# A change to a kernel

A Trainium2 kernel in Tile for eight cores. Each change is traced through the code before it is run; then its result is given, and at the end why.

## The inputs

From the reference program:

~~~python
kernel_name = 'mk_xattn_seq_d2_seqx_r2_f21963'
~~~

The reference program's inputs, by name, type and shape, before any split over the cores:

~~~text
x: bfloat16 [4, 1024, 512]
ctx_1024: bfloat16 [4, 1024, 512]
L0_xattn_Wq: bfloat16 [512, 512]
L0_xattn_bq: bfloat16 [512]
L0_xattn_Wk: bfloat16 [512, 512]
L0_xattn_bk: bfloat16 [512]
L0_xattn_Wv: bfloat16 [512, 512]
L0_xattn_bv: bfloat16 [512]
L0_xattn_Wo: bfloat16 [512, 512]
L0_xattn_bo: bfloat16 [512]
L0_xattn_gamma: bfloat16 [512]
L0_xattn_beta: bfloat16 [512]
L1_xattn_gamma: bfloat16 [512]
L1_xattn_beta: bfloat16 [512]
~~~

## The kernel

This version passes the check below.

~~~python
from concourse import bass, mybir
from concourse.masks import make_identity
from concourse.replica_groups import get_cc_xor_peer_info
BF = mybir.dt.bfloat16
FH = mybir.dt.float16
F32 = mybir.dt.float32
AF = mybir.ActivationFunctionType
ALU = mybir.AluOpType
ET = mybir.EngineType
SCALE = 1.0 / (32.0 ** 0.5)
def input_shard_spec():
    tok = (("core_a", "core_b"), "hbm", None)
    return {"x": tok, "ctx_1024": tok}
def kernel(tc, ins, outs):
    nc = tc.nc
    out = outs[0].rearrange("b s d -> (b s) d")
    out_r = out.rearrange("(r t p) d -> p r t d", r=8, p=128)
    x_in = ins["x"].rearrange("o (t p) d -> p (o t) d", p=128)
    c_in = ins["ctx_1024"].rearrange("o (t p) d -> p (o t) d", p=128)
    W = {k: ins["L0_xattn_W" + k].rearrange("(t p) d -> p t d", p=128) for k in "qkvo"}
    with (
        tc.sbuf_pool(name="cst", bufs=1) as cst,
        tc.sbuf_pool(name="pp", bufs=12) as pp,
        tc.sbuf_pool(name="yp", bufs=4) as yp,
        tc.sbuf_pool(name="pq", bufs=4) as pq,
        tc.sbuf_pool(name="wk", bufs=2) as wk,
        tc.psum_pool(name="ps_s", bufs=3) as ps_s,
        tc.psum_pool(name="ps_o", bufs=1) as ps_o,
        tc.psum_pool(name="ps_m", bufs=1) as ps_m,
    ):
        def c(shape, dt, name):
            return cst.tile(shape, dt, name=name)
        xn = c([128, 4, 512], BF, "xn")
        cn = c([128, 4, 512], BF, "cn")
        wn = {k: c([128, 4, 512], BF, "wn" + k) for k in "qkvo"}
        wT = {k: c([128, 4, 512], BF, "wT" + k) for k in "qkvo"}
        xT = c([128, 4, 512], BF, "xT")
        cT = c([128, 4, 512], BF, "cT")
        QT = [c([128, 512], FH, f"QT{i}") for i in range(4)]
        KA = [c([128, 512], FH, f"KA{i}") for i in range(4)]
        KB = [c([128, 512], FH, f"KB{i}") for i in range(4)]
        V0 = c([128, 4 * 528 + 16], BF, "V0")
        V1 = c([128, 4 * 528 + 16], BF, "V1")
        KV0 = c([128, 4, 512], BF, "KV0")
        KV1 = c([128, 2, 512], BF, "KV1")
        KV2 = c([128, 2, 512], BF, "KV2")
        ks0 = c([128, 512], F32, "ks0")
        ks1 = c([128, 512], F32, "ks1")
        bqk = c([8, 128], BF, "bqk")
        bT = c([128, 8], F32, "bT")
        rows = {n: c([128, 512], BF, "r_" + n) for n in ("bv", "bo", "g0", "b0", "g1", "b1")}
        xb = c([128, 4, 512], F32, "xb")
        ident = c([128, 128], BF, "ident")
        idh = c([128, 128], FH, "idh")
        ones = c([128, 128], BF, "ones")
        avg = c([128, 128], BF, "avg")
        ek = c([128, 4, 512], F32, "ek")
        khi = c([128, 4, 512], BF, "khi")
        khl = c([128, 2, 512], BF, "khl")
        fin = c([128, 4, 512], BF, "fin")
        gat = [c([128, 7, 512], BF, f"gat{i}") for i in range(4)]
        eps = c([128, 1], F32, "eps")
        mhalf = c([128, 1], F32, "mhalf")
        OT = c([128, 4, 4, 128], FH, "OT")
        coll = tc.collective(replica_groups=[list(range(8))],
                             shared_outs=[k[:] for k in KB] + [V1[:], KV1[:], KV2[:], ks1[:]] + [g[:] for g in gat],
                             sems=11)
        with coll as cc, tc.manual_schedule(engines={ET.PE, ET.Activation, ET.DVE, ET.Pool, ET.SP}):
            s_k0, s_k, s_v, s_kv, s_k2, s_k3, s_kvb = cc.sems[0:7]
            s_out = cc.sems[7:11]
            sp, ac = nc.sync.dma_start, nc.scalar.dma_start
            sp(out=wn["k"][:, 0:1, :], in_=W["k"][:, 0:1, :])
            ac(out=cn[:, 0:2, :], in_=c_in[:, 0:2, :])
            sp(out=wn["q"][:, 0:1, :], in_=W["q"][:, 0:1, :])
            ac(out=bqk[0:4, :], in_=ins["L0_xattn_bq"].rearrange("(a p) -> a p", p=128))
            ac(out=bqk[4:8, :], in_=ins["L0_xattn_bk"].rearrange("(a p) -> a p", p=128))
            sp(out=xn[:, 0:2, :], in_=x_in[:, 0:2, :])
            sp(out=cn[:, 2:4, :], in_=c_in[:, 2:4, :])
            sp(out=wn["v"][:], in_=W["v"])
            sp(out=xn[:, 2:4, :], in_=x_in[:, 2:4, :])
            sp(out=rows["bv"][:], in_=ins["L0_xattn_bv"][:].partition_broadcast(128))
            sp(out=wn["k"][:, 1:4, :], in_=W["k"][:, 1:4, :])
            sp(out=wn["q"][:, 1:4, :], in_=W["q"][:, 1:4, :])
            sp(out=wn["o"][:], in_=W["o"])
            for n, k in (("bo", "L0_xattn_bo"), ("g0", "L0_xattn_gamma"), ("b0", "L0_xattn_beta"),
                         ("g1", "L1_xattn_gamma"), ("b1", "L1_xattn_beta")):
                sp(out=rows[n][:], in_=ins[k][:].partition_broadcast(128))
            make_identity(nc, ident[:])
            nc.gpsimd.tensor_scalar(out=idh[:], in0=ident[:], scalar1=1.0, scalar2=0.0, op0=ALU.mult, op1=ALU.add)
            nc.gpsimd.memset(ones[:], 1.0)
            nc.gpsimd.memset(avg[:], 1.0 / 128)
            V0v = V0[:, 0:2112].rearrange("p (k h d) -> p k h d", k=4, d=33)
            nc.gpsimd.memset(V0v[:, :, :, 32:33], 1.0)
            nc.gpsimd.memset(V0[:, 2112:2128], 0.0)
            nc.gpsimd.memset(eps[:], 1e-5)
            nc.gpsimd.memset(mhalf[:], -0.5)
            pools = {"s": ps_s, "o": ps_o, "m": ps_m}
            def copy(e, o, i):
                (nc.vector.tensor_copy if e == "v" else nc.scalar.copy)(o, i)
            def trans(dst, src, t0, t1, e, pl="m"):
                n = (t1 - t0) * 128
                p = pools[pl].tile([128, 4, n], BF, name="tr", tag=pl)
                for t in range(t0, t1):
                    for dc in range(4):
                        nc.tensor.transpose(p[:, dc, (t - t0) * 128:(t - t0 + 1) * 128],
                                            src[:, t, dc * 128:(dc + 1) * 128], ident[:])
                copy(e, dst[:, :, t0 * 128:t1 * 128], p[:])
            def projT(dst, w, src, hg, c0, c1, e, pl="m"):
                bcol = hg + (4 if w == "k" else 0)
                p = pools[pl].tile([128, c1 - c0], F32, name="pj", tag=pl)
                for dc in range(4):
                    nc.tensor.matmul(p[:], lhsT=wT[w][:, dc, hg * 128:(hg + 1) * 128],
                                     rhs=src[:, dc, c0:c1], start=dc == 0, stop=dc == 3)
                if e == "v":
                    nc.vector.tensor_scalar(out=dst[hg][:, c0:c1], in0=p[:], scalar1=bT[:, bcol:bcol + 1],
                                            scalar2=None, op0=ALU.add)
                else:
                    nc.scalar.activation(out=dst[hg][:, c0:c1], in_=p[:], func=AF.Identity,
                                         bias=bT[:, bcol:bcol + 1], scale=1.0)
            def projV(kt, pl):
                p = pools[pl].tile([128, 512], F32, name="pv", tag=pl)
                for dc in range(4):
                    nc.tensor.matmul(p[:], lhsT=cT[:, dc, kt * 128:(kt + 1) * 128], rhs=wT["v"][:, dc, :],
                                     start=dc == 0, stop=dc == 3)
                nc.vector.tensor_tensor(out=V0v[:, kt, :, 0:32], in0=p[:].rearrange("p (h d) -> p h d", d=32),
                                        in1=rows["bv"][:].rearrange("p (h d) -> p h d", d=32), op=ALU.add)
            def pair_send(sem, pairs):
                for arm in tc.SwitchCoreId([ET.Pool], n=256):
                    peer = get_cc_xor_peer_info(arm.logical, 1, node_id_4=arm.node_id_4)
                    for dst, src in pairs:
                        cc.remote_dma(dst, src, remote_sem=sem, pid=peer.peer_pid,
                                      routing_id=peer.peer_routing_id, dma_engine_mask=peer.peer_dma_mask)
                cc.wait_inc(sem, 16 * len(pairs), acquire=[d for d, _ in pairs])
            def kv(dc):
                p = ps_m.tile([128, 512], F32, name="pkv", tag="m")
                for kt in range(4):
                    nc.tensor.matmul(p[:], lhsT=khi[:, kt, dc * 128:(dc + 1) * 128], rhs=cn[:, kt, :],
                                     start=kt == 0, stop=kt == 3)
                nc.vector.tensor_copy(KV0[:, dc, :], p[:])
            def ksum():
                p = ps_m.tile([128, 512], F32, name="pks", tag="m")
                for i in range(2):
                    nc.tensor.matmul(p[:], lhsT=ones[:], rhs=khl[:, i, :], start=i == 0, stop=i == 1)
                nc.vector.tensor_copy(ks0[:], p[:])
            def kvsend_a():
                pair_send(s_kv, [(KV1[:, 0:2], KV0[:, 0:2])])
            def kvsum_a():
                nc.gpsimd.tensor_tensor(out=KV0[:, 0:2], in0=KV0[:, 0:2], in1=KV1[:, 0:2], op=ALU.add)
            def kvsend_b():
                pair_send(s_kvb, [(KV2[:], KV0[:, 2:4]), (ks1[:], ks0[:])])
            def kvsum_b():
                nc.gpsimd.tensor_tensor(out=ks0[:], in0=ks0[:], in1=ks1[:], op=ALU.add)
                nc.gpsimd.tensor_tensor(out=KV0[:, 2:4], in0=KV0[:, 2:4], in1=KV2[:], op=ALU.add)
            def kphi_e(t0, t1):
                nc.scalar.activation(out=ek[:, t0:t1], in_=cn[:, t0:t1], func=AF.Exp)
            def kphi_r(t0, t1):
                nc.scalar.activation(out=khi[:, t0:t1], in_=cn[:, t0:t1], func=AF.Relu)
            def kphi_b(t):
                g = nc.gpsimd
                nc.vector.scalar_tensor_tensor(out=ek[:, t], in0=ek[:, t], scalar=-1.0, in1=khi[:, t],
                                               op0=ALU.add, op1=ALU.min)
                g.tensor_scalar(out=khi[:, t], in0=ek[:, t], scalar1=1.0, scalar2=0.0, op0=ALU.mult, op1=ALU.add)
                if t:
                    g.tensor_tensor(out=ek[:, 0], in0=ek[:, 0], in1=ek[:, t], op=ALU.add)
            def kphi_c():
                g = nc.gpsimd
                g.tensor_scalar(out=khl[:, 0], in0=ek[:, 0], scalar1=1.0, scalar2=0.0, op0=ALU.mult, op1=ALU.add)
                g.tensor_tensor(out=khl[:, 1], in0=ek[:, 0], in1=khl[:, 0], op=ALU.subtract)
            def xbias():
                for t in range(4):
                    nc.gpsimd.tensor_tensor(out=xb[:, t], in0=xn[:, t], in1=rows["bo"][:], op=ALU.add)
            A, B = 0, 1
            steps = []
            def add(hg, q0, nq, side, kts):
                steps.append((hg, q0, nq, [(side, k) for k in kts]))
            def four(hg, q0):
                for sd in (A, B):
                    add(hg, q0, 256, sd, (0, 1)), add(hg, q0, 256, sd, (2, 3))
            for q0 in (0, 256):
                add(0, q0, 256, A, (0, 1)), add(0, q0, 256, A, (2, 3))
            add(0, 0, 256, B, (0, 1)), add(0, 0, 256, B, (2, 3))
            for hg in (1, 2, 3):
                for sd in (A, B):
                    add(hg, 0, 256, sd, (0, 1)), add(hg, 0, 256, sd, (2, 3))
            for q0 in (256, 384):
                add(0, q0, 128, B, (0, 1, 2, 3))
                for hg in (1, 2, 3):
                    add(hg, q0, 128, A, (0, 1, 2, 3)), add(hg, q0, 128, B, (0, 1, 2, 3))
            NS = len(steps)
            Stile, Ptile = {}, {}
            def emitS(n):
                hg, q0, nq, ks_ = steps[n]
                Stile[n] = [ps_s.tile([128, 2, len(ks_), nq], F32, name="S", tag="s") for _ in range(2)]
                for ki, (side, kt) in enumerate(ks_):
                    K = (KA, KB)[side][hg]
                    for h in range(4):
                        r = h * 32
                        nc.tensor.matmul(Stile[n][h // 2][:, h % 2, ki, :],
                                         lhsT=K[r:r + 32, kt * 128:(kt + 1) * 128],
                                         rhs=QT[hg][r:r + 32, q0:q0 + nq],
                                         start=True, stop=True, tile_position=(r, 0))
            def emitE(n):
                hg, q0, nq, ks_ = steps[n]
                Ptile[n] = []
                for i in range(2):
                    P = (pq if n in (2, 3) else pp).tile([128, 2, len(ks_), nq], BF, name="P")
                    nc.scalar.activation(out=P[:], in_=Stile[n][i][:], func=AF.Exp, scale=SCALE)
                    Ptile[n].append(P)
            Ot = {}
            def emitAV(n, qts, first, last, t0):
                hg, q0, nq, ks_ = steps[n]
                nqt = len(qts)
                if first:
                    Ot[0] = ps_o.tile([128, nqt, 4, 48], F32, name="O", tag="o")
                O = Ot[0]
                st = first
                for h in range(4):
                    for ki, (side, kt) in enumerate(ks_):
                        for i, qt in enumerate(qts):
                            nc.tensor.matmul(O[:, i, h, :],
                                             lhsT=Ptile[n][h // 2][:, h % 2, ki, qt * 128:(qt + 1) * 128],
                                             rhs=(V0, V1)[side][:, (kt * 16 + hg * 4 + h) * 33:(kt * 16 + hg * 4 + h) * 33 + 48],
                                             start=st,
                                             stop=last and ki == len(ks_) - 1, skip_group_check=True)
                            st = False
                if last:
                    rc = wk.tile([128, nqt, 4, 1], F32, name="rc", tag=f"rc{nqt}")
                    On = wk.tile([128, nqt, 4, 32], FH, name="On", tag=f"On{nqt}")
                    nc.vector.reciprocal(rc[:], O[:, :, :, 32:33])
                    nc.vector.tensor_tensor(out=On[:], in0=O[:, :, :, 0:32],
                                            in1=rc[:].broadcast_to([128, nqt, 4, 32]), op=ALU.mult)
                    return (hg, t0, nqt, On)
            def emitOT(a, pl="m"):
                hg, t0, nqt, On = a
                pt = pools[pl].tile([128, nqt, 128], FH, name="pt", tag=pl)
                for qt in range(nqt):
                    nc.tensor.transpose(pt[:, qt, :], On[:, qt].rearrange("p h d -> p (h d)"), idh[:])
                nc.vector.tensor_copy(OT[:, hg, t0:t0 + nqt], pt[:])
            def stats(y, key):
                st = wk.tile([128, 6], F32, name="st")
                mv = wk.tile([128, 2], F32, name="mv")
                rs = wk.tile([128, 1], F32, name="rs")
                nc.vector.bn_stats(st[:], y)
                nc.vector.bn_aggr(mv[:], st[:])
                nc.gpsimd.tensor_tensor(out=rs[:], in0=mv[:, 1:2], in1=eps[:], op=ALU.add)
                nc.gpsimd.tensor_tensor(out=rs[:], in0=rs[:], in1=mhalf[:], op=ALU.pow)
                T[key] = (y, mv, rs)
            def apply(key, o, g, b, pool):
                y, mv, rs = T[key]
                if pool:
                    nb = wk.tile([128, 1], F32, name="nb")
                    nc.gpsimd.tensor_scalar(out=nb[:], in0=mv[:, 0:1], scalar1=rs[:], scalar2=-1.0,
                                            op0=ALU.mult, op1=ALU.mult)
                    nc.gpsimd.tensor_scalar(out=y, in0=y, scalar1=rs[:], scalar2=nb[:], op0=ALU.mult, op1=ALU.add)
                    nc.gpsimd.tensor_tensor(out=y, in0=y, in1=rows[g][:], op=ALU.mult)
                    nc.gpsimd.tensor_tensor(out=o, in0=y, in1=rows[b][:], op=ALU.add)
                else:
                    u = yp.tile([128, 512], F32, name="y", tag="y")
                    nc.vector.scalar_tensor_tensor(out=u[:], in0=y, scalar=mv[:, 0:1], in1=rows[g][:],
                                                   op0=ALU.subtract, op1=ALU.mult)
                    nc.vector.scalar_tensor_tensor(out=o, in0=u[:], scalar=rs[:], in1=rows[b][:],
                                                   op0=ALU.mult, op1=ALU.add)
            T = {}
            def po_mm(p, t, hg, start):
                nc.tensor.matmul(p[:], lhsT=OT[:, hg, t], rhs=wT["o"][:, hg, :], start=start, stop=hg == 3,
                                 skip_group_check=True)
            def po_res(p, t):
                nc.tensor.matmul(p[:], lhsT=avg[:], rhs=rows["bo"][:], start=True, stop=False, skip_group_check=True)
                for dc in range(4):
                    nc.tensor.matmul(p[:, dc * 128:(dc + 1) * 128], lhsT=xT[:, dc, t * 128:(t + 1) * 128],
                                     rhs=ident[:], start=False, stop=False, skip_group_check=True)
            def tA(t):
                p = ps_m.tile([128, 512], F32, name="po", tag="m")
                for hg in range(4):
                    po_mm(p, t, hg, hg == 0)
                y = yp.tile([128, 512], F32, name="y", tag="y")
                nc.vector.tensor_tensor(out=y[:], in0=p[:], in1=xb[:, t], op=ALU.add)
                stats(y[:], (t, 0))
            def tB(t, pool=False):
                T[t] = wk.tile([128, 512], F32, name="x1")
                apply((t, 0), T[t][:], "g0", "b0", pool)
            def tC(t):
                T[t, "e"] = wk.tile([128, 512], F32, name="eq")
                T[t, "r"] = wk.tile([128, 512], F32, name="rl")
                nc.scalar.activation(out=T[t, "e"][:], in_=T[t][:], func=AF.Exp)
                nc.vector.tensor_scalar(out=T[t, "r"][:], in0=T[t][:], scalar1=0.0, scalar2=None, op0=ALU.max)
            def tD(t, last=False):
                eq, rl = T[t, "e"], T[t, "r"]
                qb = T[t, "q"] = wk.tile([128, 512], BF, name="qb")
                if last:
                    nc.vector.scalar_tensor_tensor(out=qb[:], in0=eq[:], scalar=-1.0, in1=rl[:], op0=ALU.add, op1=ALU.min)
                nc.vector.scalar_tensor_tensor(out=eq[:], in0=eq[:], scalar=-1.0, in1=rl[:], op0=ALU.add, op1=ALU.min)
                if not last:
                    nc.gpsimd.tensor_scalar(out=qb[:], in0=eq[:], scalar1=1.0, scalar2=0.0, op0=ALU.mult, op1=ALU.add)
            def tail3(t, pl="m"):
                qb = T[t, "q"]
                px = pools[pl].tile([128, 4, 128], BF, name="px", tag=pl)
                for dc in range(4):
                    nc.tensor.transpose(px[:, dc], qb[:, dc * 128:(dc + 1) * 128], ident[:])
                x1T = wk.tile([128, 4, 128], BF, name="x1T")
                nc.vector.tensor_copy(x1T[:], px[:])
                T[t, "x"] = x1T
            def den(t):
                eq = T[t, "e"]
                z = wk.tile([128, 2], F32, name="z")
                T[t, "z"] = z
                nc.vector.scalar_tensor_tensor(out=eq[:], in0=eq[:], scalar=1.0, in1=ks0[:],
                                               op0=ALU.mult, op1=ALU.mult, accum_out=z[:, 0:1])
                nc.vector.tensor_scalar(out=z[:, 1:2], in0=z[:, 0:1], scalar1=1e-6, scalar2=None, op0=ALU.add)
                nc.vector.reciprocal(z[:, 0:1], z[:, 1:2])
            def pa_mm(t, ol="m"):
                pa = pools[ol].tile([128, 512], F32, name="pa", tag=ol)
                T[t, "p"] = pa
                for dc in range(4):
                    nc.tensor.matmul(pa[:], lhsT=T[t, "x"][:, dc], rhs=KV0[:, dc, :], start=dc == 0, stop=dc == 3)
            def tG(t):
                y2 = yp.tile([128, 512], F32, name="y2", tag="y")
                nc.vector.scalar_tensor_tensor(out=y2[:], in0=T[t, "p"][:], scalar=T[t, "z"][:, 0:1], in1=T[t][:],
                                               op0=ALU.mult, op1=ALU.add)
                stats(y2[:], (t, 1))
            def tH(t, pool):
                apply((t, 1), fin[:, t], "g1", "b1", pool)
            def tail_send(t):
                for arm in tc.SwitchCoreId([ET.Pool, ET.SP], n=256):
                    r = arm.logical % 8
                    if r:
                        peer = get_cc_xor_peer_info(arm.logical, r, node_id_4=arm.node_id_4)
                        cc.remote_dma(gat[t][:, r - 1], fin[:, t], remote_sem=s_out[t], pid=peer.peer_pid,
                                      routing_id=peer.peer_routing_id, dma_engine_mask=peer.peer_dma_mask)
                    else:
                        inc = 0
                        for k in range(1, 8):
                            pr = get_cc_xor_peer_info(arm.logical + k, k, node_id_4=arm.node_id_4)
                            inc += bin(pr.peer_dma_mask).count("1")
                        cc.wait_inc(s_out[t], inc, acquire=[gat[t][:]])
                        nc.sync.dma_start(out=out[t * 128:(t + 1) * 128, :], in_=fin[:, t])
                        nc.sync.dma_start(out=out_r[:, 1:8, t, :], in_=gat[t][:])
            zz = c([128, 512], BF, "zz")
            nc.vector.memset(zz[:], 0.0)
            def warm(k, pl="m"):
                p = pools[pl].tile([128, 512], F32, name="wm", tag=pl)
                for _ in range(k):
                    nc.tensor.matmul(p[:], lhsT=zz[:, 0:128], rhs=zz[:], start=True, stop=True)
            warm(5, "o")
            trans(wT["k"], wn["k"], 0, 1, "v", "m")
            warm(1, "o")
            trans(cT, cn, 0, 2, "v", "s")
            kphi_e(0, 2)
            trans(wT["q"], wn["q"], 0, 1, "a", "o")
            trans(xT, xn, 0, 2, "v", "s")
            pb = ps_m.tile([128, 8], BF, name="pb", tag="m")
            nc.tensor.transpose(pb[:], bqk[:], ident[0:8, 0:8])
            nc.vector.tensor_copy(bT[:], pb[:])
            projT(KA, "k", cT, 0, 0, 256, "v", "s")
            kphi_e(2, 4)
            kphi_r(0, 2)
            projT(QT, "q", xT, 0, 0, 256, "a", "o")
            trans(cT, cn, 2, 4, "v", "s")
            emitS(0)
            kphi_r(2, 4)
            L = lambda f, *a, **k: (lambda: f(*a, **k))
            pend, P3 = [], {}
            def ot(pl="m"):
                for a in pend:
                    emitOT(a, pl)
                pend.clear()
            b2, lo, hi = (0, 1), (0,), (1,)
            order = [(0, [(n, b2) for n in (0, 1, 4, 5)])]
            order += [(0, [(n, b2) for n in range(6 + 4 * i, 10 + 4 * i)]) for i in range(3)]
            for t, qs, base in ((2, lo, 18), (3, hi, 25)):
                order.append((t, [(2, qs), (3, qs), (base, lo)]))
                order += [(t, [(base + 1 + 2 * i, lo), (base + 2 + 2 * i, lo)]) for i in range(3)]
            seq = [(n, qs, i == 0, i == len(g) - 1, t) for t, g in order for i, (n, qs) in enumerate(g)]
            def av():
                r = emitAV(*seq.pop(0))
                if r:
                    pend.append(r)
            def last_po():
                P3[0] = ps_s.tile([128, 512], F32, name="po3", tag="s")
                po_res(P3[0], 3)
                po_mm(P3[0], 3, 0, False)
            def proj(w, hg, pl, c0=0, c1=512):
                if w == "k":
                    return L(projT, KA, "k", cT, hg, c0, c1, "v", pl)
                return L(projT, QT, "q", xT, hg, c0, c1, "v", pl)
            def wtr(w, t0, t1, pl):
                return L(trans, wT[w], wn[w], t0, t1, "v", pl)
            PRE = {
                0: [L(trans, xT, xn, 2, 4, "v", "m"), proj("k", 0, "o", 256, 512),
                    L(pair_send, s_k0, [(KB[0][:], KA[0][:])])],
                1: [proj("q", 0, "m", 256, 512)],
            }
            POST = {
                0: [wtr("v", 0, 2, "o")],
                1: [wtr("v", 2, 4, "o"), wtr("k", 1, 2, "m")],
                2: [L(projV, 0, "o"), wtr("q", 1, 2, "m")],
                3: [proj("k", 1, "o"), L(pair_send, s_k, [(KB[1][:], KA[1][:])]), proj("q", 1, "m", 0, 256)],
                4: [L(projV, 1, "o"), L(projV, 2, "m")],
                5: [L(projV, 3, "o"), L(pair_send, s_v, [(V1[:], V0[:])]), wtr("k", 2, 4, "m")],
                6: [av, proj("k", 2, "m"), av, L(pair_send, s_k2, [(KB[2][:], KA[2][:])])],
                7: [av, wtr("q", 2, 4, "m"), L(xbias)],
                8: [proj("q", 2, "m", 0, 256), av, L(kphi_b, 0)],
                9: [ot, av, av, wtr("o", 0, 2, "m"), L(kphi_b, 1)],
                10: [av, proj("k", 3, "m"), L(pair_send, s_k3, [(KB[3][:], KA[3][:])]), L(kphi_b, 2)],
                11: [av, proj("q", 3, "m", 0, 256), L(kphi_b, 3)],
                12: [ot, av, av, wtr("o", 2, 4, "m"), L(kphi_c)],
                13: [av, L(kv, 0)],
                14: [av, L(kv, 1)],
                15: [ot, av, L(kv, 2), L(kvsend_a)],
                16: [av, L(kv, 3), L(kvsum_a)],
                17: [av, proj("q", 1, "m", 256, 512), L(ksum), L(kvsend_b)],
                18: [av, proj("q", 2, "m", 256, 512), L(kvsum_b)],
                19: [ot, av, av, av, L(tA, 0)],
                20: [ot, av, proj("q", 3, "m", 256, 512), L(tB, 0, True)],
                21: [av, L(tA, 1)],
                22: [ot, av, L(tB, 1, True), L(warm, 1)],
                23: [av, L(tC, 0), L(warm, 2)],
                24: [ot, av, L(tD, 0), L(tC, 1), L(warm, 1)],
                25: [av, L(tail3, 0), L(den, 0), L(tD, 1)],
                26: [ot, av, av, av, L(tA, 2)],
                27: [ot, av, L(pa_mm, 0), L(tG, 0), L(tB, 2), L(den, 1)],
                28: [av, L(tail3, 1), L(tC, 2), L(tH, 0, True), L(tail_send, 0)],
                29: [ot, av, L(pa_mm, 1), L(tD, 2), L(tG, 1)],
                30: [av, L(pa_mm, 2), L(den, 2), L(tH, 1, True), L(tail_send, 1), L(tG, 2)],
                31: [ot, av, L(last_po), L(tH, 2, True)],
                32: [av],
            }
            PRE[30] = [L(tail3, 2)]
            for n in range(NS + 1):
                if n < NS:
                    emitE(n)
                for f_ in PRE.get(n, ()):
                    f_()
                if n + 1 < NS:
                    emitS(n + 1)
                for f_ in POST.get(n, ()):
                    f_()
                if n == 31:
                    for hg in (1, 2):
                        po_mm(P3[0], 3, hg, False)
            ot("s")
            assert not seq
            po_mm(P3[0], 3, 3, False)
            warm(10, "o")
            tail_send(2)
            stats(P3[0][:], (3, 0))
            y, mv, rs = T[3, 0]
            u = yp.tile([128, 512], F32, name="y", tag="y")
            x1 = T[3] = wk.tile([128, 512], F32, name="x1")
            eq = T[3, "e"] = wk.tile([128, 512], F32, name="eq")
            rl = wk.tile([128, 512], F32, name="rl")
            qb = wk.tile([128, 512], BF, name="qb")
            x1T = wk.tile([128, 4, 128], BF, name="x1T")
            H = [slice(0, 256), slice(256, 512)]
            nc.vector.scalar_tensor_tensor(out=u[:], in0=y, scalar=mv[:, 0:1], in1=rows["g0"][:],
                                           op0=ALU.subtract, op1=ALU.mult)
            for h in H:
                nc.vector.scalar_tensor_tensor(out=x1[:, h], in0=u[:, h], scalar=rs[:], in1=rows["b0"][:, h],
                                               op0=ALU.mult, op1=ALU.add)
            for h in H:
                nc.scalar.activation(out=eq[:, h], in_=x1[:, h], func=AF.Exp)
                nc.scalar.activation(out=rl[:, h], in_=x1[:, h], func=AF.Relu)
            for i, h in enumerate(H):
                nc.vector.scalar_tensor_tensor(out=qb[:, h], in0=eq[:, h], scalar=-1.0, in1=rl[:, h],
                                               op0=ALU.add, op1=ALU.min)
                px = pools["sm"[i]].tile([128, 2, 128], BF, name="px", tag="sm"[i])
                for dc in range(2):
                    nc.tensor.transpose(px[:, dc], qb[:, i * 256 + dc * 128:i * 256 + (dc + 1) * 128], ident[:])
                copy("va"[i], x1T[:, 2 * i:2 * i + 2], px[:])
            nc.vector.scalar_tensor_tensor(out=eq[:], in0=eq[:], scalar=-1.0, in1=rl[:], op0=ALU.add, op1=ALU.min)
            den(3)
            y2 = yp.tile([128, 512], F32, name="y2", tag="y")
            st2 = wk.tile([128, 2, 6], F32, name="st2")
            pas = [pools["so"[i]].tile([128, 256], F32, name="pa", tag="so"[i]) for i in range(2)]
            for i, h in enumerate(H):
                for dc in range(4):
                    nc.tensor.matmul(pas[i][:], lhsT=x1T[:, dc], rhs=KV0[:, dc, h], start=dc == 0, stop=dc == 3)
                nc.vector.scalar_tensor_tensor(out=y2[:, h], in0=pas[i][:], scalar=T[3, "z"][:, 0:1], in1=x1[:, h],
                                               op0=ALU.mult, op1=ALU.add)
                nc.vector.bn_stats(st2[:, i], y2[:, h])
            mv = wk.tile([128, 2], F32, name="mv")
            rs = wk.tile([128, 1], F32, name="rs")
            nc.vector.bn_aggr(mv[:], st2[:])
            nc.gpsimd.tensor_tensor(out=rs[:], in0=mv[:, 1:2], in1=eps[:], op=ALU.add)
            nc.gpsimd.tensor_tensor(out=rs[:], in0=rs[:], in1=mhalf[:], op=ALU.pow)
            T[3, 1] = (y2[:], mv, rs)
            tH(3, False)
            tail_send(3)
~~~

## The check

Each version is built for the chip and then run in the instruction-level simulator with its race detector on. The run must end, and the outputs must be finite and agree with the reference within bounds. A version can fail by a data race, a semaphore race, a deadlock, NaN or inf, wrong values, a read of memory that it has not written, or a refusal by the build. The simulator fills memory that was never written with NaN and refuses most reads of bytes that still belong to an earlier tile. Tile gives a tile its slot at its first write; tiles of one tag take their slots in the order in which the code first writes them, while other ready work may be reordered; a deadlock over slots is found when the kernel is built.

## Change 1, to the kernel above

~~~diff
--- before.py
+++ after.py
@@ -4,10 +4,14 @@
 BF = mybir.dt.bfloat16
 FH = mybir.dt.float16
 F32 = mybir.dt.float32
+I32 = mybir.dt.int32
+U8 = mybir.dt.uint8
 AF = mybir.ActivationFunctionType
 ALU = mybir.AluOpType
 ET = mybir.EngineType
 SCALE = 1.0 / (32.0 ** 0.5)
+Q2MAX, K2MAX = 256.0, 450.0
+E_ = 2.718281828459045
 def input_shard_spec():
     tok = (("core_a", "core_b"), "hbm", None)
     return {"x": tok, "ctx_1024": tok}
@@ -61,13 +65,22 @@
         gat = [c([128, 7, 512], BF, f"gat{i}") for i in range(4)]
         eps = c([128, 1], F32, "eps")
         mhalf = c([128, 1], F32, "mhalf")
+        blk = c([128, 4], BF, "blk")
+        econ = c([128, 1], F32, "econ")
+        cnt = c([128, 8], BF, "cnt")
+        cnt1 = c([128, 4], BF, "cnt1")
+        tot = c([128, 1], F32, "tot")
+        flag = c([128, 1], I32, "flag")
+        msk = c([128, 512], U8, "msk")
+        OSL = c([128, 4, 2, 128], FH, "OSL")
         OT = c([128, 4, 4, 128], FH, "OT")
         coll = tc.collective(replica_groups=[list(range(8))],
-                             shared_outs=[k[:] for k in KB] + [V1[:], KV1[:], KV2[:], ks1[:]] + [g[:] for g in gat],
-                             sems=11)
+                             shared_outs=[k[:] for k in KB] + [V1[:], KV1[:], KV2[:], ks1[:]] + [g[:] for g in gat] + [cnt1[:]],
+                             sems=12)
         with coll as cc, tc.manual_schedule(engines={ET.PE, ET.Activation, ET.DVE, ET.Pool, ET.SP}):
             s_k0, s_k, s_v, s_kv, s_k2, s_k3, s_kvb = cc.sems[0:7]
             s_out = cc.sems[7:11]
+            s_c = cc.sems[11]
             sp, ac = nc.sync.dma_start, nc.scalar.dma_start
             sp(out=wn["k"][:, 0:1, :], in_=W["k"][:, 0:1, :])
             ac(out=cn[:, 0:2, :], in_=c_in[:, 0:2, :])
@@ -94,6 +107,12 @@
             nc.gpsimd.memset(V0[:, 2112:2128], 0.0)
             nc.gpsimd.memset(eps[:], 1e-5)
             nc.gpsimd.memset(mhalf[:], -0.5)
+            nc.gpsimd.memset(econ[:], E_)
+            nc.gpsimd.memset(blk[:], 0.0)
+            for j in range(4):
+                nc.gpsimd.memset(blk[32 * j:32 * j + 32, j:j + 1], 1.0)
+            nc.gpsimd.memset(msk[:], 0)
+            nc.gpsimd.memset(OSL[:], 0.0)
             pools = {"s": ps_s, "o": ps_o, "m": ps_m}
             def copy(e, o, i):
                 (nc.vector.tensor_copy if e == "v" else nc.scalar.copy)(o, i)
@@ -236,6 +255,80 @@
                 for qt in range(nqt):
                     nc.tensor.transpose(pt[:, qt, :], On[:, qt].rearrange("p h d -> p (h d)"), idh[:])
                 nc.vector.tensor_copy(OT[:, hg, t0:t0 + nqt], pt[:])
+            def sq(src, key):
+                SQ[key] = wk.tile([128, 512], BF, name="sq", tag="qb")
+                nc.gpsimd.tensor_tensor(out=SQ[key][:], in0=src[:], in1=src[:], op=ALU.mult)
+            def count(key, col, lim):
+                p = ps_m.tile([128, 4, 4], F32, name="nr", tag="m")
+                for t in range(4):
+                    nc.tensor.matmul(p[:, t], lhsT=SQ[key][:, t * 128:(t + 1) * 128], rhs=blk[:],
+                                     start=t == 0, stop=t == 3, skip_group_check=True)
+                j = wk.tile([128, 16], BF, name="junk")
+                nc.vector.scalar_tensor_tensor(out=j[:], in0=p[:].rearrange("p a b -> p (a b)"), scalar=lim,
+                                               in1=ones[:, 0:16], op0=ALU.is_le, op1=ALU.mult,
+                                               accum_out=cnt[:, col:col + 1])
+            def csend():
+                pair_send(s_c, [(cnt1[:], cnt[:, 0:4])])
+            def decide():
+                p = ps_m.tile([128, 12], F32, name="nt", tag="m")
+                nc.tensor.matmul(p[:, 0:8], lhsT=ones[:], rhs=cnt[:], start=True, stop=False, skip_group_check=True)
+                nc.tensor.matmul(p[:, 8:12], lhsT=ones[:], rhs=cnt1[:], start=False, stop=True, skip_group_check=True)
+                nc.vector.reduce_sum(tot[:], p[:], axis=mybir.AxisListType.X)
+                nc.vector.tensor_scalar(out=flag[:], in0=tot[:], scalar1=12 * 2048 - 0.5, scalar2=None, op0=ALU.is_lt)
+            def slow_unit(t, hg):
+                O = ps_o.tile([128, 1, 4, 48], F32, name="O", tag="o")
+                for h in range(4):
+                    r = h * 32
+                    mx = wk.tile([128, 3], F32, name="mx")
+                    def s_mm(side):
+                        S = ps_m.tile([128, 512], F32, name="Ss", tag="m")
+                        nc.tensor.matmul(S[:], lhsT=QT[hg][r:r + 32, t * 128:(t + 1) * 128],
+                                         rhs=(KA, KB)[side][hg][r:r + 32, :], start=True, stop=True,
+                                         tile_position=(r, 0))
+                        return S
+                    for side in (0, 1):
+                        S = s_mm(side)
+                        nc.vector.reduce_max(mx[:, side:side + 1], S[:], axis=mybir.AxisListType.X)
+                    nc.vector.tensor_scalar(out=mx[:, 2:3], in0=mx[:, 0:1], scalar1=mx[:, 1:2], scalar2=-1.0,
+                                            op0=ALU.max, op1=ALU.mult)
+                    for side in (0, 1):
+                        S = s_mm(side)
+                        u = wk.tile([128, 512], F32, name="eq")
+                        P = wk.tile([128, 512], BF, name="qb")
+                        PT = wk.tile([128, 4, 128], BF, name="x1T")
+                        nc.vector.tensor_scalar(out=u[:], in0=S[:], scalar1=mx[:, 2:3], scalar2=SCALE,
+                                                op0=ALU.add, op1=ALU.mult)
+                        nc.gpsimd.tensor_tensor(out=P[:], in0=econ[:].broadcast_to([128, 512]), in1=u[:], op=ALU.pow)
+                        pt = ps_m.tile([128, 4, 128], BF, name="px", tag="m")
+                        for kt in range(4):
+                            nc.tensor.transpose(pt[:, kt], P[:, kt * 128:(kt + 1) * 128], ident[:])
+                        nc.vector.tensor_copy(PT[:], pt[:])
+                        for kt in range(4):
+                            v = (kt * 16 + hg * 4 + h) * 33
+                            nc.tensor.matmul(O[:, 0, h, :], lhsT=PT[:, kt], rhs=(V0, V1)[side][:, v:v + 48],
+                                             start=h == 0 and side == 0 and kt == 0, stop=side == 1 and kt == 3,
+                                             skip_group_check=True)
+                rc = wk.tile([128, 1, 4, 1], F32, name="rc", tag="rc1")
+                On = wk.tile([128, 1, 4, 32], FH, name="On", tag="On1")
+                nc.vector.reciprocal(rc[:], O[:, :, :, 32:33])
+                nc.vector.tensor_tensor(out=On[:], in0=O[:, :, :, 0:32],
+                                        in1=rc[:].broadcast_to([128, 1, 4, 32]), op=ALU.mult)
+                pt = ps_m.tile([128, 128], FH, name="pt", tag="m")
+                nc.tensor.transpose(pt[:], On[:].rearrange("p a h d -> p (a h d)"), idh[:])
+                nc.vector.tensor_copy(OT[:, hg, t] if t < 2 else OSL[:, hg, t - 2], pt[:])
+            def guard():
+                idx = {e: nc.engines[e].value_load(flag[0:1, 0:1], min_val=0, max_val=1)
+                       for e in (ET.PE, ET.DVE, ET.Pool)}
+                for arm in tc.Switch(idx, 2, hint="guard"):
+                    if arm:
+                        nc.vector.memset(msk[:], 1)
+                        for t in range(4):
+                            for hg in range(4):
+                                slow_unit(t, hg)
+            def merge(t, a, b):
+                nc.vector.copy_predicated(OT[:, a:b, t], msk[:, 0:(b - a) * 128].rearrange("p (a b) -> p a b", b=128),
+                                          OSL[:, a:b, t - 2])
+            SQ = {}
             def stats(y, key):
                 st = wk.tile([128, 6], F32, name="st")
                 mv = wk.tile([128, 2], F32, name="mv")
@@ -378,6 +471,7 @@
             def last_po():
                 P3[0] = ps_s.tile([128, 512], F32, name="po3", tag="s")
                 po_res(P3[0], 3)
+                merge(3, 0, 3)
                 po_mm(P3[0], 3, 0, False)
             def proj(w, hg, pl, c0=0, c1=512):
                 if w == "k":
@@ -393,31 +487,32 @@
             POST = {
                 0: [wtr("v", 0, 2, "o")],
                 1: [wtr("v", 2, 4, "o"), wtr("k", 1, 2, "m")],
-                2: [L(projV, 0, "o"), wtr("q", 1, 2, "m")],
+                2: [L(projV, 0, "o"), wtr("q", 1, 2, "m"), L(sq, KA[0], "k0")],
                 3: [proj("k", 1, "o"), L(pair_send, s_k, [(KB[1][:], KA[1][:])]), proj("q", 1, "m", 0, 256)],
-                4: [L(projV, 1, "o"), L(projV, 2, "m")],
+                4: [L(projV, 1, "o"), L(projV, 2, "m"), L(sq, KA[1], "k1")],
                 5: [L(projV, 3, "o"), L(pair_send, s_v, [(V1[:], V0[:])]), wtr("k", 2, 4, "m")],
-                6: [av, proj("k", 2, "m"), av, L(pair_send, s_k2, [(KB[2][:], KA[2][:])])],
-                7: [av, wtr("q", 2, 4, "m"), L(xbias)],
-                8: [proj("q", 2, "m", 0, 256), av, L(kphi_b, 0)],
+                6: [av, proj("k", 2, "m"), av, L(count, "k0", 0, K2MAX), L(sq, QT[0], "q0"),
+                    L(pair_send, s_k2, [(KB[2][:], KA[2][:])])],
+                7: [av, wtr("q", 2, 4, "m"), L(count, "k1", 1, K2MAX), L(sq, KA[2], "k2")],
+                8: [proj("q", 2, "m", 0, 256), av, L(kphi_b, 0), L(count, "q0", 4, Q2MAX)],
                 9: [ot, av, av, wtr("o", 0, 2, "m"), L(kphi_b, 1)],
                 10: [av, proj("k", 3, "m"), L(pair_send, s_k3, [(KB[3][:], KA[3][:])]), L(kphi_b, 2)],
-                11: [av, proj("q", 3, "m", 0, 256), L(kphi_b, 3)],
-                12: [ot, av, av, wtr("o", 2, 4, "m"), L(kphi_c)],
-                13: [av, L(kv, 0)],
-                14: [av, L(kv, 1)],
-                15: [ot, av, L(kv, 2), L(kvsend_a)],
-                16: [av, L(kv, 3), L(kvsum_a)],
-                17: [av, proj("q", 1, "m", 256, 512), L(ksum), L(kvsend_b)],
-                18: [av, proj("q", 2, "m", 256, 512), L(kvsum_b)],
-                19: [ot, av, av, av, L(tA, 0)],
-                20: [ot, av, proj("q", 3, "m", 256, 512), L(tB, 0, True)],
-                21: [av, L(tA, 1)],
-                22: [ot, av, L(tB, 1, True), L(warm, 1)],
+                11: [av, proj("q", 3, "m", 0, 256), L(count, "k2", 2, K2MAX), L(sq, KA[3], "k3"), L(kphi_b, 3)],
+                12: [ot, av, av, wtr("o", 2, 4, "m")],
+                13: [av, proj("q", 1, "m", 256, 512), L(sq, QT[1], "q1"), L(count, "k3", 3, K2MAX)],
+                14: [av, proj("q", 2, "m", 256, 512), L(csend), L(sq, QT[2], "q2"), L(count, "q1", 5, Q2MAX)],
+                15: [ot, av, proj("q", 3, "m", 256, 512), L(sq, QT[3], "q3"), L(kphi_c), L(count, "q2", 6, Q2MAX)],
+                16: [av, L(kv, 0), L(count, "q3", 7, Q2MAX)],
+                17: [av, L(kv, 1), L(kvsend_a), L(xbias)],
+                18: [av, L(kv, 2), L(decide)],
+                19: [ot, av, av, av, L(guard), L(tA, 0)],
+                20: [ot, av, L(kv, 3), L(ksum), L(kvsend_b), L(tB, 0, True)],
+                21: [av, L(tA, 1), L(kvsum_a)],
+                22: [ot, av, L(tB, 1, True), L(kvsum_b)],
                 23: [av, L(tC, 0), L(warm, 2)],
                 24: [ot, av, L(tD, 0), L(tC, 1), L(warm, 1)],
                 25: [av, L(tail3, 0), L(den, 0), L(tD, 1)],
-                26: [ot, av, av, av, L(tA, 2)],
+                26: [ot, av, av, av, L(merge, 2, 0, 4), L(tA, 2)],
                 27: [ot, av, L(pa_mm, 0), L(tG, 0), L(tB, 2), L(den, 1)],
                 28: [av, L(tail3, 1), L(tC, 2), L(tH, 0, True), L(tail_send, 0)],
                 29: [ot, av, L(pa_mm, 1), L(tD, 2), L(tG, 1)],
@@ -440,6 +535,7 @@
                         po_mm(P3[0], 3, hg, False)
             ot("s")
             assert not seq
+            merge(3, 3, 4)
             po_mm(P3[0], 3, 3, False)
             warm(10, "o")
             tail_send(2)
~~~

### Trace

1. Hunks in order.
- Header: `I32`, `U8`, `Q2MAX, K2MAX = 256.0, 450.0`, `E_`.
- Constants: `blk, econ, cnt, cnt1, tot, flag, msk, OSL`; `cnt1[:]` joins `shared_outs`; `sems=12`, `s_c = cc.sems[11]`.
- Pool memsets of `econ, blk, msk, OSL`.
- New functions `sq` (tag `qb`), `count` and `decide` (PSUM tag `m`), `csend`, `slow_unit` (tags `o`, `m`, `eq`, `qb`, `x1T`, `mx`, `rc1`, `On1`), `guard` (a runtime Switch on PE, DVE, Pool), `merge`.
- `last_po` gains `merge(3, 0, 3)`; the end gains `merge(3, 3, 4)`.
- POST table: counts added; the late q projections move earlier; `kphi_c`, `kv`, `ksum`, `kvsend_*`, `kvsum_*` and `xbias` move later; one `warm` goes.

2. SBUF space, bytes per partition, padded to 32. The old `cst` is 150176: 49152 for xn, cn, wn, wT, xT, cT; 12288 for QT/KA/KB; 8512 V; 8192 KV; 4096 ks; 288 bqk/bT; 6144 rows; 8192 xb; 1024 for four 128-wide tiles; 18432 ek/khi/khl/fin; 28672 gat; 64; 4096 OT; 1024 zz. `pp` adds 24576, `pq` 8192, `yp` 8192, and `wk` 2 × 9248 = 18496, giving 209632. The growth is six small tiles at 32 = 192, `msk` 512, `OSL` 2048, and `mx` and `junk` 2 × 64 = 128, total 2880. The new sum is 212512. The Trainium skill's SBUF page gives about 208 KiB = 212992. It fits by a few hundred bytes, provided the default tag is the name, so `sq` shares `qb`. Any further constants of the builder are not printed.

3. PSUM space. An S tile is 2·2·256·4 = 4096 bytes, two banks, times 3; plus one `o` and one `m` bank: 8 banks. New tiles are at most 2 KiB in `o` and `m`. No growth.

4. `sq` slots, two of `qb`. k0 is written at POST 2, k1 at 4; at 6 `count k0` precedes `sq q0`; at 7 `count k1` precedes `sq k2`; 8 counts q0; 11 counts k2, then writes k3; 13 writes q1, counts k3; 14 writes q2 with q1 live, counts q1; 15 writes q3, counts q2; 16 counts q3. At most two are live, and each waited release stands earlier in code. The tail's first `qb` comes at 24. Sources: `KA[0]` is complete after PRE 0, `QT[0]` after PRE 1, `KA[1]` at POST 3, `KA[2]` at 6, `KA[3]` at 10, QT[1..3] upper halves at 13, 14, 15, each before its `sq`.

5. `count`. lhsT is [128,128], rhs `blk` [128,4], output p[:, t] four columns. `start=t == 0` clears the bank's bits; t = 1..3 hit columns whose bits are clear, so they overwrite, as the PSUM page says. All 16 columns are written before DVE reads them. One PSUM input and one SBUF input are legal for DVE. `accum_out=cnt[:, col:col + 1]` is bf16: the value is at most 16, exact. Could a low-precision check refuse it? No printed line decides that; the engine's stated restriction on the accumulator read concerns int32. It stays a risk.

6. `csend` at POST 14. Columns 0:4 are written by counts at 6, 7, 11, 13, all earlier. The one transfer is awaited as 16 on its own `s_c`, used once. Later counts write columns 5..7, disjoint from the source. Both cores' Pool streams hold the same send order (k0, k, v, k2, k3, c, kv, kvb). Does any peer need something behind its own wait? `count k3` needs `sq k3` at 11, ahead of `csend`; `sq q2` comes after it. No cycle.

7. `decide` at 18. All eight `cnt` columns are written by 16, and `cnt1` is acquired at 14. Second matmul, columns 8:12, `start=False` with clear bits: overwrite. The maximum sum is 12·128·16 = 24576, threshold 24575.5: `flag` is 0 when all norms pass, 1 otherwise. Sums are exact in fp32.

8. `guard` at 19. av totals: two at 6, then 3, 4, 6, 7, 8, 10, 11, 12, 13, 14, 15, 16 at POST 18, and 19 at POST 19. Entry 18 is `(18, lo)`, the last of its group, so `O` is fully read and the `o` bank is free for `slow_unit`. The hg 3 pair for t = 0, 1 went through `ot` at the head of 19, so a slow write to `OT[:, hg, t]` for t < 2 comes after the fast one, before `tA(0)`.

9. `On` from entry 18 is still in `pend` at the guard; its transpose is at POST 20. It has tag `On1`, `bufs=2`, and `slow_unit` allocates 16 more `On1`. Can the second one wait for the pending tile, which PE reads only after the arm? Slots come from a free pool. Unit 0 takes the other slot, its transpose inside the same unit releases it, and unit 1 takes that again. Under strict rotation this would be a cycle; the allocator is stated to be a free pool, so it closes.

10. Inside `slow_unit`, tag `m` with one slot: S is read by `reduce_max` before the next `s_mm`; the later S is read into `u` before `pt` is first written; `pt` is copied before the next S. No holder waits on a successor. Row tiles r = 0..96 write the same `m` bank, but DVE reads and releases stand between them, so none overlap. The last V slice ends at 63·33+48 = 2127 ≤ 2128. Pool's `pow` reads only SBUF. Only PE, DVE and Pool are used, matching `idx`. QT is complete at 15; KB and V1 were acquired by 10.

11. `merge`. `msk` and `OSL` are initialised by Pool memsets, so arm 0 leaves no unwritten reads. `merge(2, 0, 4)` at 26: t = 2, hg 3 finishes with av total 25 at POST 25, and `ot` heads 26. `merge(3, 0, 3)` at 31: hg 2 of t = 3 finishes at total 32 in POST 30, and `ot` heads 31, before `last_po`. `merge(3, 3, 4)` follows `ot("s")`. The matmuls reading `OT` come after each. Total av is 34, equal to 16+9+9, so `assert not seq` holds.

12. Moved blocks. `kphi_b(3)` at 11 precedes `kphi_c` at 15 and `kv(0)` at 16. `kv(0), kv(1)` precede `kvsend_a` at 17; `kvsum_a` is at 21. `kv(2)` at 18, `kv(3)` and `ksum` at 20 precede `kvsend_b`; `kvsum_b` at 22 precedes `den(0)` at 25 and `pa_mm(0)` at 27. `xbias` at 17 precedes `tA(0)` at 19. The upper q projections now come earlier than their first S use (step 19 onward).

13. Values. With flag 0, `copy_predicated` changes nothing and the arithmetic matches the passing version. With flag 1, the slow path computes the same softmax with the maximum subtracted. Either way the result agrees; the input magnitudes are not printed.

14. Weighing: no race, cycle or unwritten read follows from the lines. The riskiest new access is the arm's reuse of `On1` while one tile is pending; the transpose at the end of each `slow_unit`, which returns the other slot, closes it. Residual risks are the bf16 `accum_out`, the margin of a few hundred bytes, and runtime Switch details. The forecast is a pass.

Verdict before the run: it passes the check (chance of passing: 68 in 100).

### Result

The version deadlocked.

~~~text
concourse.bass_interp.DeadlockException: Deadlock detected!
Tile On_3226 (needed by I-3054, BassTileSwitchBlock from kernel.py::322) is waiting for a slot of tag 'On1' of pool 'wk' (bufs=2); only 1 of that tag's slots is held (by On_3024), but this control-flow block can't start until as many are free as its body uses.
If the tiles on a line above must be live at the same time, raise bufs= for their tag or give some of them another tag.
Core 0, ins I-5873, InstMatmult from kernel.py::358 deadlocked waiting for instruction I-3231, InstTensorCopy from kernel.py::318 to complete in instruction I-5873
Core 0, ins I-5873, InstMatmult from kernel.py::358 deadlocked waiting for instruction I-3054, BassTileSwitchBlock from kernel.py::322 to start in instruction I-5873
Core 0, ins I-5873, InstMatmult from kernel.py::358 deadlocked waiting for instruction I-5870, InstMatmult from kernel.py::317 to start in instruction I-5873
Core 0, ins I-5874, InstMatmult from kernel.py::358 deadlocked waiting for instruction I-3407, InstTensorCopy from kernel.py::318 to complete in instruction I-5874
Core 0, ins I-5874, InstMatmult from kernel.py::358 deadlocked waiting for instruction I-5870, InstMatmult from kernel.py::317 to start in instruction I-5874
Core 0, ins I-5874, InstMatmult from kernel.py::358 deadlocked waiting for instruction I-5873, InstMatmult from kernel.py::358 to start in instruction I-5874
Core 0, ins I-5875, InstMatmult from kernel.py::358 deadlocked waiting for instruction I-5874, InstMatmult from kernel.py::358 to start in instruction I-5875
Core 0, ins I-5876, InstMatmult from kernel.py::358 deadlocked waiting for instruction I-3759, InstTen
~~~

## Trying a fix

The message says that `On_3226`, needed by the switch block `I-3054`, waits on tag `On1` of `wk` with `bufs=2` while `On_3024` holds one slot. A control-flow block starts only when as many slots are free as its body needs for new tiles. The arm makes sixteen `On1` tiles in `slow_unit`, so it wants both slots at its start. The third `av` of POST 19 is the nineteenth entry of `seq`, `(18, lo)`, last of its group; its `On` goes into `pend`. The `ot` that transposes it heads POST 20, behind `L(guard)` in PE order, so block and transpose wait for each other. Step 9 assumed one free slot would do. The added `L(guard)` set this off. A repair must empty `pend` before the guard; an `ot` there adds no space, unlike a third slot. The message's list is cut at its end.

~~~diff
--- before.py
+++ after.py
@@ -506,5 +506,5 @@
                 17: [av, L(kv, 1), L(kvsend_a), L(xbias)],
                 18: [av, L(kv, 2), L(decide)],
-                19: [ot, av, av, av, L(guard), L(tA, 0)],
+                19: [ot, av, av, av, ot, L(guard), L(tA, 0)],
                 20: [ot, av, L(kv, 3), L(ksum), L(kvsend_b), L(tB, 0, True)],
                 21: [av, L(tA, 1), L(kvsum_a)],
~~~

The added `ot` transposes and copies the pending tile, so both `On1` slots are free at the guard, and the `ot` of POST 20 finds `pend` empty. The body's other tags are free too: `qb` after `count` at 16, `rc1` and `o` after the normalisation, `m` after the copy, while `eq`, `x1T` and `mx` are unused before. No space is added. Faults hidden so far may show in `value_load`, the bf16 `accum_out` or `copy_predicated`; a pass is likelier than not. Chance of passing: 77 in 100.

The patched version passed the check.

The run confirms that emptying `pend` before the guard cures the deadlock; the patched version was not run on a chip. It does not show whether the arm with `slow_unit` was taken. The patch gives up the distance between the last `av` and its transpose, which PE now issues before `emitS(21)`. A tag of its own for the `On` of `slow_unit`, with `bufs=1` and 256 bytes more, is another place, untested. So "A repair must empty `pend` before the guard" was too strict: the message itself offers another tag or a larger `bufs=`. Whether a third slot would be enough is not shown either.

## Why change 1 failed

The message gives the deciding rule: a control-flow block waits until all the slots that its body needs for new tiles are free, and does not take them one at a time. Before the change no block used the tag `On1`. Each pending tile of that tag was transposed by an `ot` that the code issues before the next group's `On` is written, and no instruction ahead of that `ot` waited for its slot, so two slots were enough.

On a chip. The build stops while the instructions are being ordered, so no program exists and nothing reaches a chip.

The trace in hindsight. Step 9 found the right pending tile and the right PE order, then dismissed them: "Unit 0 takes the other slot, its transpose inside the same unit releases it, and unit 1 takes that again." That treated the arm as straight-line code. Asking what must be free at the block's entry, and where the release of each live tile is issued, would have shown the cycle.

Step 14 repeated the same closing, though it named this access as the riskiest. The counts in steps 2, 7, 8 and 11 stand on recount: a sum of 212512 bytes, 24576, 16 entries before POST 19, and 34 in total.

To carry over. When a Switch is placed in software-pipelined code, list for every pool tag whose tiles in the body are all made there the tiles still live at the block's entry, and require the body's full slot count to be free before the block starts, with none of the releases that this needs issued after it on an engine the block occupies, or otherwise waiting for the block.
